# A change to a kernel

A Trainium2 kernel in raw Bass. Each change is traced through the code before it is run; then its result is given, and at the end why.

## The inputs

From the reference program:

~~~python
kernel_name = 'mk_gnn_resnorm_d4_gnn_r64_6934a2'
~~~

The reference program's inputs, by name, type and shape:

~~~text
x: float32 [100000, 64]
src: int32 [50000]
dst: int32 [50000]
edge_weight: float32 [50000]
edge_weight1: float32 [50000, 1]
L0_gnn_W0: float32 [6, 64, 128]
L0_gnn_b0: float32 [128]
L0_gnn_W1: float32 [6, 128, 64]
L0_gnn_b1: float32 [64]
L1_gnn_W_sl: float32 [64, 64]
L1_gnn_b_sl: float32 [64]
L1_gnn_W_sr: float32 [64, 64]
L1_gnn_Wg_l: float32 [64, 256]
L1_gnn_bg_l: float32 [256]
L1_gnn_Wg_r: float32 [64, 256]
L1_gnn_bg_r: float32 [256]
L1_gnn_att: float32 [4, 64]
L1_gnn_b_gat: float32 [64]
L1_gnn_gamma: float32 [64]
L1_gnn_beta: float32 [64]
L2_gnn_W: float32 [64, 64]
L2_gnn_root: float32 [64, 64]
L2_gnn_bias: float32 [64]
L3_gnn_W: float32 [64, 256]
L3_gnn_att_src: float32 [4, 64]
L3_gnn_att_dst: float32 [4, 64]
L3_gnn_bias: float32 [256]
L3_gnn_dense_w: float32 [256, 64]
L3_gnn_dense_b: float32 [64]
~~~

## The kernel

This version passes the check below. Parts that the changes do not touch are left out, as marked.

~~~python
import concourse.bass as bass
from concourse import mybir
from concourse.alu_op_type import AluOpType as ALU
from contextlib import ExitStack
F32 = mybir.dt.float32
I32 = mybir.dt.int32
ACT = mybir.ActivationFunctionType
AX = mybir.AxisListType
N = 100000
E = 50000
D = 64
HID = 128
# ... lines 13 to 16 left out
C = T + 1
K8 = 8
NG = C // K8
# ... lines 20 to 22 left out
CB = N
XW = D + 2
XL = D + HEADS
RING = 6
# ... lines 27 to 36 left out
        self.handle, self.base = handle, base
    def __call__(self, n):
        return self.handle, self.base + n
class Paced:
    def __init__(self, steps):
        self.steps = steps
        self.number = next(steps, None)
    def to(self, n):
        while self.number is not None and self.number < n:
            self.number = next(self.steps, None)
    def end(self):
        self.to(1 << 30)
class Staggered:
    def __init__(self, chains, apart):
        self.chains, self.apart = [Paced(c) for c in chains], apart
    def to(self, n):
        while True:
            at = [(c.number + i * self.apart, i) for i, c in enumerate(self.chains) if c.number is not None]
            if not at or min(at)[0] >= n:
                return
            c = self.chains[min(at)[1]]
            c.to(c.number + 1)
    def end(self):
        self.to(1 << 30)
# ... lines 61 to 68 left out
def bass_gnn_resnorm(nc, x, src, dst, edge_weight, edge_weight1, W0, b0, W1, b1, W_sl, b_sl, W_sr, Wg_l, bg_l,
# ... lines 70 to 79 left out
    def dram(name, shape, dt=F32):
        return nc.dram_tensor(name, shape, dt, kind="Internal").ap()
    def sb(ctx, name, shape, dt=F32):
        named[name] = named.get(name, 0) + 1
        return ctx.enter_context(nc.sbuf_tensor(f"{name}_{named[name]}", shape, dt))
# ... lines 85 to 90 left out
    x1, x2 = (dram(n, (CB + RP, D)) for n in ("x1", "x2"))
    hh, x3 = (dram(n, (CB + RP, XL)) for n in ("h_sage", "x3"))
    srows = dram("head_sums", (RP, W4))
    hs_t = dram("source_features", (RP, D))
    PS = [stack.enter_context(nc.psum_tensor(f"bank{b}", [P, 512], F32)) for b in range(8)]
# ... lines 96 to 129 left out
    def weights():
        chain, loaded, spread = sem("chain", 67), sem("weights_loaded", 0), sem("weights_spread", 0)
        with ExitStack() as ctx:
# ... lines 133 to 160 left out
            def load_weights(e):
                def put(o, i_):
                    made.append(1)
                    e.dma_start(o, i_).then_inc(loaded.handle, 16)
# ... lines 165 to 203 left out
            with nc.Block() as block:
                @block.sync
                def _(e):
# ... lines 207 to 225 left out
                def _(e):
# ... lines 227 to 232 left out
                def _(e):
# ... lines 234 to 265 left out
                def _(e):
# ... lines 267 to 276 left out
                    e.wait_ge(*loaded(16 * LOADS))
# ... lines 278 to 327 left out
    class Work:
        def __init__(self, ctx, tag, steps, rounds, banks, names, outs, held=None, loads=1, wide=()):
            lanes = len(banks)
            self.steps, self.rounds, self.bank, self.held = steps, rounds, banks, held
            self.mine = [sum(l in self.lanes(r) for r in range(rounds)) for l in range(lanes)]
            self.chain = [sem(f"{tag}_chain{l}", steps * n) for l, n in enumerate(self.mine)]
            self.loaded = [sem(f"{tag}_loaded{l}", 16 * loads * n) for l, n in enumerate(self.mine)]
            self.stored = [[sem(f"{tag}_stored{b}{l}", 16 * k * n) for l, n in enumerate(self.mine)]
                           for b, k in enumerate(outs)]
            self.outs = outs
            self.buf = {n: [sb(ctx, f"{tag}_{n}{l}", [P, 512]) for l in range(lanes)] for n in names}
            self.out = [[sb(ctx, f"{tag}_out{b}{l}", [P, K8 * (XL if b in wide else D)]) for l in range(lanes)]
                        for b in range(len(outs))]
        def lanes(self, r):
            n = len(self.bank)
            return range(n) if self.held is None else range(min(n, self.held - n * r))
        def at(self, r, l, n):
            return self.chain[l](r * self.steps + n)
        def n(self, r, n):
            return r * self.steps + n
        def b(self, name, l):
            return self.buf[name][l][:, :]
    def turn_tensor(e, W, r, n, src_ap, loaded=False):
        yield W.n(r, n)
        for l in W.lanes(r):
            if loaded:
                e.wait_ge(*W.loaded[l](16 * (r + 1)))
# ... lines 355 to 358 left out
    def piece(W, name):
        return lambda l, q: W.buf[name][l][:, q * P:(q + 1) * P]
    def turn_scalar(e, W, r, n, into):
        yield W.n(r, n + 1)
        for l in W.lanes(r):
            e.wait_ge(*W.at(r, l, n + 1))
            e.copy(W.b(into, l), W.bank[l][0][:, :]).then_inc(W.chain[l].handle, 1)
    def unturn_vector(e, W, r, n, b, u=0):
        yield W.n(r, n + 1)
        for l in W.lanes(r):
            e.wait_ge(*W.at(r, l, n + 1))
            e.wait_ge(*W.stored[b][l](16 * (r * W.outs[b] + u)))
            e.tensor_copy(W.out[b][l][:, :], W.bank[l][0][:, :]).then_inc(W.chain[l].handle, 1)
    def unturn_sync(e, W, r, n, b, to):
        yield W.n(r, n)
        for l in W.lanes(r):
            e.wait_ge(*W.at(r, l, n))
            table, rows_ = to(l, r)
            e.dma_start(table, W.out[b][l][0:rows_, :]).then_inc(W.stored[b][l].handle, 16)
    def unturn_parts_tensor(e, W, r, n, name, w):
        yield W.n(r, n)
        for l in W.lanes(r):
            e.wait_ge(*W.at(r, l, n))
            for q in range(4):
                two = W.buf[name][l][:, q * P:(q + 1) * P]
                e.matmul(W.bank[l][1][:, q * 4 * HEADS:(q + 1) * 4 * HEADS], two, wts[w][:], start=True, stop=True)
                m = e.transpose(W.bank[l][0][:, q * P:(q + 1) * P], two, ident[:])
            m.then_inc(W.chain[l].handle, 1)
    def unturn_parts_vector(e, W, r, n, b, keep=None):
        yield W.n(r, n + 1)
        for l in W.lanes(r):
            e.wait_ge(*W.at(r, l, n + 1))
            e.wait_ge(*W.stored[b][l](16 * r * W.outs[b]))
            to = W.out[b][l][:].rearrange("p (k d) -> p k d", d=XL)
            parts = W.bank[l][1][:, 0:K8 * 2 * HEADS].rearrange("p (k h) -> p k h", k=K8)
            if keep is not None:
                e.tensor_copy(keep(r, l), parts)
            e.tensor_copy(to[:, :, 0:D], W.bank[l][0][:, :].rearrange("p (k d) -> p k d", d=D))
            e.tensor_copy(to[:, :, D:XL], parts[:, :, 0:HEADS]).then_inc(W.chain[l].handle, 1)
# ... lines 398 to 404 left out
    def act(e, W, r, n, o, i_, func, b=None, v=None, scale=1.0):
# ... lines 406 to 424 left out
    def norm_tensor(e, W, r, n, y, centred=False):
# ... lines 426 to 428 left out
        yield from mm(e, W, r, n + 1, 0, [(wts["mean"][:], "tmp")])
    def norm_scalar(e, W, r, n, y, centred=False):
        if centred:
            yield from act(e, W, r, n, "tmp", y, ACT.Square)
        else:
            yield from act(e, W, r, n + 1, "tmp", None, ACT.Square, b=1)
            n += 1
        yield from act(e, W, r, n + 2, "tmp", None, ACT.Ln, b=0, v=eps_col)
        yield from act(e, W, r, n + 3, "tmp", "tmp", ACT.Exp, scale=-0.5)
    def norm_vector(e, W, r, n, o, y, centred=False, affine=False):
        n += 4 if centred else 5
        yield W.n(r, n)
        for l in W.lanes(r):
            e.wait_ge(*W.at(r, l, n))
            c = W.b(y, l) if centred else W.bank[l][1][:, :]
            e.tensor_tensor(W.b(o, l), c, W.b("tmp", l), ALU.mult).then_inc(W.chain[l].handle, 1)
# ... lines 445 to 458 left out
    def gat_vector(e, W, r, n, o, xT):
# ... lines 460 to 465 left out
        yield from stt(e, W, r, n + 10, "a", "a", -1.0, xT, ALU.add, ALU.add)
        yield from norm_vector(e, W, r, n + 11, o, "a")
    def stores_end(e, W):
        for l in range(len(W.bank)):
            for b, n in enumerate(W.outs):
                e.wait_ge(*W.stored[b][l](16 * n * W.mine[l]))
# ... lines 472 to 475 left out
    def dense_load(e, W, r):
        at, n = node_rows(DENSE_LANES * r + W.place)
        e.dma_start(W.buf["in"][0][0:n, :], x[at:at + n * K8, :].rearrange("(p k) d -> p (k d)", k=K8)
                    ).then_inc(W.loaded[0].handle, 16)
    def dense_sync(e, W, lo, hi):
        def into(tab):
            def rows_at(l, r):
                at, n = node_rows(DENSE_LANES * r + W.place)
                return tab[at:at + n * K8, :].rearrange("(p k) d -> p (k d)", k=K8), n
# ... lines 485 to 488 left out
        for r in range(lo, hi):
            if r + 1 < W.rounds:
# ... lines 491 to 493 left out
            for b, n, tab in ((0, U1 + 3, x1), (1, U2 + 2, hh), (2, U3 + 3, x2), (3, U4 + 2, x3), (0, U5 + 2, out)):
                yield from unturn_sync(e, W, r, n, b, into(tab))
    def turn_and_mm(e, W, r, n, name, w):
        yield W.n(r, n)
        e.wait_ge(*W.at(r, 0, n))
        for q in range(4):
            e.transpose(W.bank[0][0][:, q * P:(q + 1) * P], W.buf[name][0][:, q * P:(q + 1) * P], ident[:])
        e.matmul(W.bank[0][1][:, :], w, W.b(name, 0), start=True, stop=True).then_inc(W.chain[0].handle, 1)
    def dense_tensor(e, W, lo, hi):
        for r in range(lo, hi):
# ... lines 504 to 506 left out
            e.matmul(W.bank[0][1][:, :], wts["w00"][:, 0, :], W.b("xT", 0), start=True, stop=True)
            e.matmul(W.bank[0][0][:, :], wts["w00"][:, 1, :], W.b("xT", 0), start=True, stop=True).then_inc(W.chain[0].handle, 1)
# ... lines 509 to 514 left out
            yield from turn_and_mm(e, W, r, U3, "xT", wts["bd_l2root"][:])
# ... lines 516 to 519 left out
            yield from turn_tensor(e, W, r, U5, piece(W, "xT"))
    def dense_scalar(e, W, lo, hi):
        for r in range(lo, hi):
            yield from turn_scalar(e, W, r, T0, "xT")
# ... lines 524 to 535 left out
    def dense_vector(e, W, lo, hi):
        for r in range(lo, hi):
# ... lines 538 to 543 left out
            yield from tt(e, W, r, Y + 3, "a", "a", "xT", ALU.add)
# ... lines 545 to 547 left out
            yield from gat_vector(e, W, r, GM + 1, "xT", "yT")
            yield from unturn_vector(e, W, r, U3, 2)
            yield from tt(e, W, r, N3 - 1, "a", "a", "xT", ALU.add)
            yield from norm_vector(e, W, r, N3, "yT", "a")
            yield from unturn_parts_vector(e, W, r, U4, 3)
            yield from norm_vector(e, W, r, L3 + 2, "xT", "a", True)
            yield from unturn_vector(e, W, r, U5, 0, 1)
    ring, of_first, weighted, sums = [], [], [], []
    def stage_buffers(ctx):
# ... lines 557 to 559 left out
        sums[:] = [sb(ctx, f"sums{i}", [P, K8, D]) for i in range(3)]
    heads_bank = PS[4]
    def columns(tab, g, base=0):
        return tab[base:base + RP, :].rearrange("(p c) d -> p c d", c=C)[:, g * K8:(g + 1) * K8, :]
    def in_slots(n, per):
        return [sum(per(g) for g in range(i, NG, n)) for i in range(n)]
    class Stage:
        def __init__(self, table, top, index, weight, kind, k=0):
            self.table, self.top, self.index, self.weight, self.kind, self.k = table, top, index, weight, kind, k
            self.placed = kind == "placed"
# ... lines 570 to 574 left out
            self.added = sem("added", NG if kind in ("up", "mean") else 0)
            if kind in ("placed", "hop", "up"):
                self.stored = [sem(f"rows_stored{i}", 16 * n) for i, n in enumerate(in_slots(3, lambda g: 1))]
# ... lines 578 to 584 left out
    def gather(e, tab, index, into, top):
        return e.indirect_dma_start(out=into, out_offset=None, in_=tab,
                                    in_offset=bass.IndirectOffsetOnAxis(ap=index, axis=0), bounds_check=top,
                                    oob_is_err=False)
    def stage_gpsimd(e, st):
        for g in range(NG):
# ... lines 591 to 594 left out
            for k in range(tiles(g)):
                t = g * K8 + k
                into = ring[g % RING][:, k, 0:XW if st.placed else D]
                gather(e, st.table, st.index[:, t:t + 1], into, st.top).then_inc(st.gathered[g % RING].handle, 16)
# ... lines 599 to 608 left out
    def feed_vector(e, st, g, wd=None):
# ... lines 610 to 627 left out
        t = g * K8 + k
        m = st.rows_of(g) if st.weight is None else weighted[g % 2][:]
        if k == 0 and st.weight is not None:
            e.wait_ge(*st.weighed(g + 1))
        if t == 0:
            e.tensor_copy(s[:, 0, :], m[:, 0, :]).then_inc(st.summed.handle, 1)
            return
        e.wait_ge(*st.summed(t))
        b = s[:, k - 1, :] if k else s_before[:, K8 - 1, :]
        e.scalar_tensor_tensor(s[:, k, :], b, go[:, t:t + 1], m[:, k, :], ALU.mult, ALU.add).then_inc(st.summed.handle, 1)
    def fix_vector(e, st, s):
# ... lines 639 to 667 stand in the diff
                yield from unturn_parts_tensor(e, W, j, n, "aT", "lpair")
                yield from own_tensor(e, W, j, n + 2)
            else:
                yield from mm(e, W, j, 4, 1, [(wts["bd_l2root"][:], "xT"), (wts["bd_l2w"][:], "aT")])
                yield from norm_tensor(e, W, j, 7, "a")
                yield from unturn_parts_tensor(e, W, j, n, "aT", "g3pair")
    def mean_scalar(e, W, kind):
        for j in range(W.rounds):
            yield from turn_scalar(e, W, j, 0, "xT")
            yield from turn_scalar(e, W, j, 2, "aT")
            if kind == "h":
                yield from act(e, W, j, 5, "aT", None, ACT.Identity, b=1, v=wts["v_bsl"])
                yield from own_scalar(e, W, j, ROWS_OUT[kind] + 2)
            else:
                yield from act(e, W, j, 5, "a", None, ACT.Relu, b=1, v=wts["v_bl2"])
                yield from norm_scalar(e, W, j, 7, "a")
    def mean_vector(e, W, kind):
        for j in range(W.rounds):
            if kind == "x3":
                yield from tt(e, W, j, 6, "a", "a", "xT", ALU.add)
                yield from norm_vector(e, W, j, 7, "aT", "a")
            yield from unturn_parts_vector(e, W, j, ROWS_OUT[kind], 0, W.keep)
            if kind == "h":
                yield from own_vector(e, W, j, ROWS_OUT[kind] + 2)
    def own_tensor(e, W, r, n):
        for a in range(2):
            half, m = slice(a * D, (a + 1) * D), n + 6 * a
            yield W.n(r, m)
            for l in W.lanes(r):
                e.wait_ge(*W.at(r, l, m))
                for c in range(2):
                    i = e.matmul(W.bank[l][c][:, :], wts["glown"][half, c * P:(c + 1) * P], W.buf["aT"][l][half, :],
# ... lines 700 to 708 left out
            for l in W.lanes(r):
                e.wait_ge(*W.at(r, l, m + 4))
                for q in range(4):
                    i = e.transpose(W.bank[l][1][:, q * HEADS:(q + 1) * HEADS], W.buf["lin"][l][0:HEADS, q * P:(q + 1) * P],
                                    ident[0:HEADS, 0:HEADS])
                i.then_inc(W.chain[l].handle, 1)
    def own_scalar(e, W, r, n):
        for a in range(2):
# ... lines 717 to 724 left out
            for l in W.lanes(r):
                e.wait_ge(*W.at(r, l, m + 3))
                e.activation(W.buf["lin"][l][0:HEADS, :], W.bank[l][0][0:HEADS, :], ACT.Identity,
                             bias=wts["v_lin"][0:HEADS, 0:1]).then_inc(W.chain[l].handle, 1)
    def own_vector(e, W, r, n):
        for a in range(2):
            yield W.n(r, n + 6 * a + 5)
            for l in W.lanes(r):
                e.wait_ge(*W.at(r, l, n + 6 * a + 5))
                e.tensor_copy(W.keep_own(r, l)[:, a::2, :], W.bank[l][1][:, 0:4 * HEADS].rearrange("p (q h) -> p q h", h=HEADS)
                              ).then_inc(W.chain[l].handle, 1)
    def paced_sums(e, st, g, s, s_before, steps, lo, hi):
        for k in range(tiles(g)):
            sum_vector(e, st, g, k, s, s_before)
# ... lines 739 to 772 stand in the diff
        with ExitStack() as ctx:
            stage_buffers(ctx)
            wd = sb(ctx, "w_times_dis", [P, C])
            w = sb(ctx, "w", [P, C])
            own = sb(ctx, "own_place", [P, C, 2])
            xs = [sb(ctx, f"x_placed{i}", [P, K8, XW]) for i in range(3)]
            cat = [sb(ctx, f"cat{i}", [P, HOPS + 1, K8, D]) for i in range(2)]
            turned_t = [sb(ctx, f"conv_in{i}", [P, 512]) for i in range(3)]
            hid = [sb(ctx, f"hidden{i}", [P, 512]) for i in range(2)]
            ybuf = [sb(ctx, f"conv_out{i}", [P, HOPS + 1, K8, D]) for i in range(2)]
            y_in = [ybuf[0][:, i, :, :] for i in range(3)]
# ... lines 784 to 789 left out
            d, dnext, one, l_, dw, dc, rw, rc, rr, deg, cnt, _, r_, ipt, irest, sc = scratch[0:16]
# ... lines 791 to 798 left out
            V = {n: i + 1 for i, n in enumerate(
                "cleared floats masks tests scans links turned ends carry filled sums counts over kept rooted roots "
# ... lines 801 to 804 left out
            dense = [Work(ctx, f"dense{l}", DENSE_STEPS, len(range(l, DB, DENSE_LANES)), [two],
                          ("in", "xT", "yT", "a", "b", "tmp"), (2, 1, 1, 1), wide=(1, 3))
                     for l, two in enumerate(((PS[0], PS[1]), (PS[2], PS[3]), (PS[5], PS[6])))]
            for l, W in enumerate(dense):
                W.place = l
# ... lines 810 to 825 left out
            y_got = [[sem(f"y_loaded{i}", 16 * n) for i, n in enumerate(in_slots(3, lambda g: 1))] for _ in ups]
# ... lines 827 to 833 left out
            def early(slot):
                return (slot + 1) / SLOTS * (EARLY * DENSE_STEPS + 2 * APART)
            def late(slot):
                return EARLY * DENSE_STEPS + (slot + 1) / LATE * ((dense[0].rounds - EARLY) * DENSE_STEPS + 2 * APART)
            def early_steps(of, e):
                return Staggered([of(e, W, 0, EARLY) for W in dense], APART)
            def late_steps(of, e):
                return Staggered([of(e, W, EARLY, W.rounds) for W in dense], APART)
# ... lines 842 to 859 left out
            def conv_turn(e, g, m):
# ... lines 861 to 866 left out
                two = cat[g % 2][:, m, :, :].rearrange("p k d -> p (k d)")
                for q in range(4):
                    t = e.transpose(PS[n % 2][:, q * P:(q + 1) * P], two[:, q * P:(q + 1) * P], ident[:])
                t.then_inc(conv["turned"].handle, 1)
            def conv_mult(e, g, m):
# ... lines 872 to 875 left out
                for a in range(2):
                    half = slice(a * D, (a + 1) * D)
                    t = e.matmul(PS[2 + a][:, :], wts["w0pair"][half, m, :], turned_t[n % 3][half, :], start=m == 0, stop=m == HOPS)
# ... lines 879 to 908 left out
            def conv_out_scalar(e, g):
                e.wait_ge(*y_put[g % 2](16 * K6 * (g // 2)))
                for k in range(0, K8, 2):
                    into, of = y_columns(g, k)
                    e.wait_ge(*conv["product"](K8 * g + k + 1))
                    e.copy(into, of).then_inc(conv["out_a"].handle, 1)
            def conv_out_vector(e, g):
                e.wait_ge(*y_put[g % 2](16 * K6 * (g // 2)))
                for k in range(1, K8, 2):
                    into, of = y_columns(g, k)
                    e.wait_ge(*conv["product"](K8 * g + k + 1))
                    e.tensor_copy(into, of).then_inc(conv["out_v"].handle, 1)
# ... lines 921 to 940 left out
            def x1_scale(e, g):
                e.wait_ge(*rooted(g + 1))
                e.wait_ge(*ups[-1].stored[g % 3](16 * (g // 3)))
                e.tensor_tensor(o_buf[g % 3], v_buf[g % 2], over(rs[g % 2][:], D), ALU.mult).then_inc(ups[-1].added.handle, 1)
            def x1_rows(e, g):
# ... lines 946 to 949 left out
                if g >= 2:
                    e.wait_ge(*ups[-1].added(g - 1))
                e.tensor_tensor(v, sums[g % 3][:], y_in[g % 3], ALU.add).then_inc(x1v.handle, 1)
# ... lines 953 to 967 left out
            with nc.Block() as block:
                @block.gpsimd
                def _(e):
# ... lines 971 to 978 left out
                    for st, before in zip(in_order, [None] + in_order):
# ... lines 980 to 982 left out
                        elif before is not None:
                            for i in range(3):
                                e.wait_ge(*before.stored[i](16 * in_slots(3, lambda g: 1)[i]))
                        stage_gpsimd(e, st)
                @block.sync
                def _(e):
# ... lines 989 to 1014 left out
                    for g in range(NG):
# ... lines 1016 to 1021 left out
                        e.dma_start(columns(xc, g), ring[i][:, :, 0:D]).then_inc(xc_put[i].handle, 16)
                        steps.to(early(g - 1))
                    for g in range(NG):
                        steps.to(early(NG + g - 1))
                    for n, st in enumerate(hops):
                        for g in range(NG):
                            e.wait_ge(*st.ended(g))
                            e.dma_start(columns(hop[n + 1], g), sums[g % 3][:]).then_inc(st.stored[g % 3].handle, 16)
                            steps.to(early((2 + n) * NG + g - 1))
                    steps.end()
                    def cat_load(g):
                        if g >= 2:
                            e.wait_ge(*conv["turned"](6 * (g - 1)))
                        for m in range(HOPS):
                            e.dma_start(cat[g % 2][:, m, :, :], columns(hop[m], g)).then_inc(cat_in[g % 2].handle, 16)
                    def y_store(g):
                        e.wait_ge(*conv["out_a"](4 * (g + 1)))
                        e.wait_ge(*conv["out_v"](4 * (g + 1)))
                        for k in range(HOPS + 1):
                            e.dma_start(columns(ytab[k], g), ybuf[g % 2][:, k, :, :]).then_inc(y_put[g % 2].handle, 16)
                    for i in range(3):
                        e.wait_ge(*hops[-1].stored[i](16 * in_slots(3, lambda g: 1)[i]))
# ... lines 1044 to 1053 left out
                    for n, st in enumerate(ups):
                        def y_load(g):
                            if g >= 3 and st.k:
                                e.wait_ge(*st.added(g - 2))
                            elif g >= 3:
                                e.wait_ge(*x1v(7 * (g - 3) + 4))
                            elif n:
                                e.wait_ge(*ups[n - 1].added(NG))
                            e.dma_start(y_in[g % 3], columns(ytab[st.k], g)).then_inc(y_got[n][g % 3].handle, 16)
                            if st.k == 0:
                                e.dma_start(xc_in[g % 3], columns(xc, g)).then_inc(xc_in_got[g % 3].handle, 16)
                        y_load(0)
                        y_load(1)
                        for g in range(NG):
                            if g + 2 < NG:
                                y_load(g + 2)
                            if st.k:
                                e.wait_ge(*st.added(g + 1))
                                e.dma_start(columns(utab[st.k], g), o_buf[g % 3]).then_inc(st.stored[g % 3].handle, 16)
                                steps.to(late(n * NG + g - 1))
                            elif g:
                                e.wait_ge(*st.added(g))
                                e.dma_start(columns(x1, g - 1, CB), o_buf[(g - 1) % 3]).then_inc(st.stored[(g - 1) % 3].handle, 16)
                        if st.k == 0:
                            e.wait_ge(*st.added(NG))
                            e.dma_start(columns(x1, NG - 1, CB), o_buf[(NG - 1) % 3]).then_inc(st.stored[(NG - 1) % 3].handle, 16)
                        elif st.k == 1:
                            steps.end()
                    for W in dense:
                        stores_end(e, W)
                    for i in range(3):
                        e.wait_ge(*ups[-1].stored[i](16 * in_slots(3, lambda g: 1)[i]))
                @block.tensor
                def _(e):
                    e.wait_ge(*iv(V["masks"]))
                    e.matmul(PS[5][:, 0:P], ones[:], diag[:], start=True, stop=True).then_inc(it.handle, 1)
                    e.wait_ge(*iv(V["links"]))
                    e.transpose(PS[6][:, 0:P], link[:], ident[:]).then_inc(it.handle, 1)
                    e.wait_ge(*iv(V["ends"]))
                    e.matmul(PS[7][:, 0:2], link[:], tails, start=True, stop=True)
                    e.matmul(PS[7][:, 2:4], linkT[:], heads, start=True, stop=True).then_inc(it.handle, 1)
                    steps = early_steps(dense_tensor, e)
                    for g in range(2 * NG):
                        steps.to(early(g))
                    for n, st in enumerate(hops):
# ... lines 1099 to 1105 stand in the diff
                    for W in dense:
                        e.wait_ge(*W.at(EARLY - 1, 0, DENSE_STEPS))
                    for g in range(1, NG):
                        stage_tensor(e, top, g - 1, hops[-1])
                        if g == NG - 1:
                            stage_tensor(e, top, g, None)
                            carry_tensor(e, top, cat[g % 2][:, HOPS, :, :])
                        conv_tensor(e, g - 1)
                    conv_tensor(e, NG - 1)
                    conv_out(e, NG - 1)
                    e.wait_ge(*conv["out_a"](4 * NG))
                    e.wait_ge(*conv["out_v"](4 * NG))
                    steps = late_steps(dense_tensor, e)
                    for n, st in enumerate(ups):
                        for g in range(NG):
# ... lines 1121 to 1127 stand in the diff
                @block.scalar
                def _(e):
                    e.wait_ge(*iv(V["kept"]))
                    e.activation(r_[:, 0:T], r_[:, 0:T], ACT.Sqrt).then_inc(ia.handle, 1)
                    e.preload_act_table_set("natural_log_exp_and_others")
                    steps = early_steps(dense_scalar, e)
                    steps.end()
                    for g in range(NG):
                        conv_scalar(e, g)
                    conv_out_scalar(e, NG - 1)
                    steps = late_steps(dense_scalar, e)
                    steps.end()
# ... lines 1140 to 1147 left out
                def _(e):
# ... lines 1149 to 1219 left out
                    e.wait_ge(*iv(V["sums"]))
# ... lines 1221 to 1248 left out
                    for g in range(2 * NG):
                        steps.to(early(g))
                    for n, st in enumerate(hops):
                        for g in range(NG):
                            slot = (2 + n) * NG + g
                            feed_vector(e, st, g, wd)
                            e.wait_ge(*st.stored[g % 3](16 * (g // 3)))
                            paced_sums(e, st, g, sums[g % 3], sums[(g - 1) % 3], steps, early(slot - 1), early(slot))
                        if n == 0:
# ... lines 1258 to 1261 left out
                            e.scalar_tensor_tensor(rw[:, 0:T], d[:, 0:T], float(CB), dw[:, 0:T], ALU.add,
# ... lines 1263 to 1267 left out
                    steps.end()
                    none = Paced(iter(()))
                    for g in range(NG):
# ... lines 1271 to 1273 left out
                        paced_sums(e, top, g, cat[g % 2][:, HOPS, :, :], cat[(g - 1) % 2][:, HOPS, :, :], none, 0, 0)
# ... lines 1275 to 1282 left out
                    for n, st in enumerate(ups):
                        for g in range(NG):
                            slot = n * NG + g
# ... lines 1286 to 1288 left out
                            if g >= 3 and st.k:
                                e.wait_ge(*st.added(g - 2))
                            elif g >= 3:
                                e.wait_ge(*x1v(7 * (g - 3) + 1))
                            if st.k:
                                paced_sums(e, st, g, sums[g % 3], sums[(g - 1) % 3], steps, late(slot - 1), late(slot))
                                e.wait_ge(*st.ended(g))
                                e.wait_ge(*y_got[n][g % 3](16 * (g // 3 + 1)))
                                e.wait_ge(*st.stored[g % 3](16 * (g // 3)))
                                e.tensor_tensor(o_buf[g % 3], sums[g % 3][:], y_in[g % 3], ALU.add).then_inc(st.added.handle, 1)
                                continue
                            paced_sums(e, st, g, sums[g % 3], sums[(g - 1) % 3], none, 0, 0)
                            if g:
                                x1_scale(e, g - 1)
                            x1_rows(e, g)
                        if st.k == 1:
                            steps.end()
                    x1_spread(e, NG - 1)
                    x1_scale(e, NG - 1)
    def mean_stage(kind, tab, into, parts, own_part=None):
# ... lines 1309 to 1339 stand in the diff
        e.wait_ge(*fv(FILL["packed"]))
        e.matmul(bank[:, 0:H2], link_end[:], own[:, :, T], start=True, stop=True).then_inc(ft.handle, 1)
    def fill_vector(e, fv, ft, parts, own_part, own, fill, last, bank, lg):
        p = lambda a, b: parts[:, :, a:b].rearrange("p c h -> p h c")
        n = slice(0, T)
        e.tensor_copy(own[:, 0:HEADS, :], p(HEADS, H2))
        e.tensor_tensor(own[:, HEADS:, :], p(0, HEADS), p(HEADS, H2), ALU.add).then_inc(fv.handle, 1)
        e.wait_ge(*fv(FILL["own"]))
        if own_part is None:
            e.scalar_tensor_tensor(own[:, HEADS:, :], own[:, HEADS:, :], 0.2, own[:, HEADS:, :], ALU.mult,
                                   ALU.max).then_inc(fv.handle, 1)
        else:
            e.tensor_tensor(own[:, HEADS:, :], own[:, HEADS:, :], own_part[:].rearrange("p c h -> p h c"),
# ... lines 1353 to 1369 left out
    def logits2(parts, own_part, lg):
# ... lines 1371 to 1379 left out
        with ExitStack() as ctx:
# ... lines 1381 to 1389 left out
            lanes = [{n: sb(ctx, f"quad_{n}{l}", [P, 512]) for n in ("turned", "z0", "z1", "lin")} for l in range(2)]
# ... lines 1391 to 1393 left out
            def at(l, r, n):
                return chain[l](8 * r + n)
            def got_all(i):
                return got[i % RING](16 * sum(tiles(g) for g in ORDER[i % RING:i + 1:RING]))
            def of(i, l):
                return pair[i % RING][:, 4 * l:4 * l + 4, :]
            def quads_tensor(e, l):
                for i in range(NG):
# ... lines 1402 to 1421 left out
                    for q in range(4):
                        m = e.transpose(bank(l, 1)[:, q * HEADS:(q + 1) * HEADS], lanes[l]["lin"][0:HEADS, q * P:(q + 1) * P],
                                        ident[0:HEADS, 0:HEADS])
                    m.then_inc(chain[l].handle, 1)
            def quads_scalar(e, l):
                for i in range(NG):
# ... lines 1428 to 1437 left out
                    e.activation(lanes[l]["lin"][0:HEADS, :], bank(l, 0)[0:HEADS, :], ACT.Identity,
                                 bias=wts["v_lin"][0:HEADS, 0:1]).then_inc(chain[l].handle, 1)
            def quad_vector(e, i, l):
# ... lines 1441 to 1447 left out
                e.tensor_tensor(sums4[l][:, 0:n, :], of(i, l)[:, 0:n, P:PW], own[:, 0:HEADS, c].rearrange("p h c -> p c h"),
# ... lines 1449 to 1475 left out
            with nc.Block() as block:
                @block.sync
                def _(e):
                    def load(i):
                        if i >= 2:
                            e.wait_ge(*masked(i - 1))
                        e.dma_start(node[i % 2][:], columns(hh, ORDER[i], CB)[:, :, 0:D]).then_inc(node_in[i % 2].handle, 16)
                    e.dma_start(fixrow[:], columns(hh, NG - 1, CB)[:, K8 - 1, 0:D]).then_inc(fixed_in.handle, 16)
                    load(0)
                    load(1)
                    for i in range(NG):
                        g = ORDER[i]
                        e.wait_ge(*got_all(i))
                        e.dma_start(columns(hs_t, g)[:, 0:tiles(g), :], pair[i % RING][:, 0:tiles(g), D:P]
# ... lines 1490 to 1495 left out
                def _(e):
                    e.wait_ge(*last_moved(1))
                    for i in range(NG):
# ... lines 1499 to 1504 left out
                        for k in range(tiles(g)):
                            t = g * K8 + k
                            gather(e, hh, comb[:, t:t + 1], pair[i % RING][:, k, D:PW], CB + RP - 1).then_inc(got[i % RING].handle, 16)
                @block.tensor
                def _(e):
# ... lines 1510 to 1512 left out
                    Staggered([quads_tensor(e, l) for l in range(2)], 4).end()
                @block.scalar
                def _(e):
                    Staggered([quads_scalar(e, l) for l in range(2)], 4).end()
                @block.vector
                def _(e):
# ... lines 1519 to 1528 left out
                    fill_vector(e, fv, ft, parts, own_part, own, fill, last, PS[7], lg)
# ... lines 1530 to 1534 left out
    def logits3(parts, lg):
# ... lines 1536 to 1539 left out
        with ExitStack() as ctx:
# ... lines 1541 to 1547 left out
            with nc.Block() as block:
                @block.sync
                def _(e):
                    for g in range(NG):
                        e.wait_ge(*got_all(g))
                        e.dma_start(columns(hs_t, g)[:, 0:tiles(g), :], rows_[g % RING][:, 0:tiles(g), 0:D]
# ... lines 1554 to 1557 left out
                def _(e):
                    for g in range(NG):
# ... lines 1560 to 1562 left out
                        for k in range(tiles(g)):
                            t = g * K8 + k
                            gather(e, x3, comb[:, t:t + 1], rows_[g % RING][:, k, :], CB + RP - 1).then_inc(got[g % RING].handle, 16)
                @block.tensor
                def _(e):
                    fill_tensor(e, fv, ft, own, PS[0])
                @block.vector
                def _(e):
                    fill_vector(e, fv, ft, parts, None, own, fill, last, PS[0], lg)
# ... lines 1572 to 1581 left out
    def softmax_terms(lg, tiny):
# ... lines 1583 to 1586 left out
        with ExitStack() as ctx:
# ... lines 1588 to 1598 left out
            with nc.Block() as block:
                @block.tensor
                def _(e):
# ... lines 1602 to 1609 left out
                def _(e):
# ... lines 1611 to 1613 left out
                def _(e):
# ... lines 1615 to 1683 left out
    def attend(tab, v2, lg):
# ... lines 1685 to 1698 left out
        with ExitStack() as ctx:
            lanes = [Work(ctx, f"attend{l}", STEPS, n, [banks[l]], ("raw1", "xT", "aT", "a", "b", "tmp", "gt0", "gt1"),
                          (1 if v2 else 0,)) for l, n in enumerate(in_slots(LANES, lambda g: 1))]
            hs = [sb(ctx, f"features{i}", [P, K8, D]) for i in range(LANES)]
            raw = [W.buf["raw1"][0][:].rearrange("p (k d) -> p k d", k=K8) for W in lanes]
# ... lines 1704 to 1713 left out
            def at(g, n):
                return lanes[g % LANES].at(g // LANES, 0, n)
            def turned_in(g):
                return at(g, 12)
            def rows_tensor(e, l):
                W = lanes[l]
                for j in range(W.rounds):
                    g = LANES * j + l
                    yield from turn_tensor(e, W, j, 0, piece(W, "raw1"), True)
                    yield W.n(j, 2)
                    e.wait_ge(*ended(g + 1))
                    for i in range(4):
                        q, c = i // 2, i % 2
                        def part(l_, n):
                            lo = n * 2 * W4 + q * W4 + c * P
                            return O[g % 5][:].rearrange("p k d -> p (k d)")[:, lo:lo + P]
                        yield from turn_tensor(e, W, j, 2 + 3 * i, part)
# ... lines 1731 to 1733 left out
                        if i == 3 and not v2:
                            m = e.matmul(W.bank[0][1][:, :], wts["center"][:], W.b("xT", 0), start=False, stop=True)
# ... lines 1736 to 1740 left out
                    yield from turn_tensor(e, W, j, LAST, piece(W, "aT"))
            def rows_scalar(e, l):
                W = lanes[l]
                for j in range(W.rounds):
                    yield from turn_scalar(e, W, j, 0, "xT")
# ... lines 1746 to 1754 left out
                    if v2:
                        e.wait_ge(*W.stored[0][0](16 * j))
# ... lines 1757 to 1759 left out
            def rows_vector(e, l):
                W = lanes[l]
                for j in range(W.rounds):
                    if v2:
                        yield from gat_vector(e, W, j, HD, "aT", "xT")
                    else:
                        yield from norm_vector(e, W, j, HD + 1, "aT", "a", True)
            def steps_of(rows_, e):
                return Staggered([rows_(e, l) for l in range(LANES)], APART)
            def due(slot, part):
                return (slot + part - 1.2) * APART
            with nc.Block() as block:
                @block.sync
                def _(e):
                    def load(g):
# ... lines 1775 to 1777 left out
                        e.dma_start(hs[l][:, 0:tiles(g), :], columns(hs_t, g)[:, 0:tiles(g), :]).then_inc(got[l].handle, 16)
                        if v2:
                            if g >= LANES:
                                e.wait_ge(*owned(g - LANES + 1))
                            e.dma_start(mine[l], columns(tab, g, CB)[:, :, 0:D]).then_inc(mine_in[l].handle, 16)
                    def load_raw(g):
# ... lines 1784 to 1787 left out
                        e.dma_start(raw[l], columns(x1 if v2 else tab, g, CB)[:, :, 0:D]).then_inc(lanes[l].loaded[0].handle, 16)
                    def store(g):
                        W = lanes[g % LANES]
                        e.wait_ge(*at(g, STEPS))
                        e.dma_start(columns(x2, g, CB), W.out[0][0][:].rearrange("p (k d) -> p k d", k=K8)
                                    ).then_inc(W.stored[0][0].handle, 16)
# ... lines 1794 to 1797 left out
                    for g in range(NG):
                        n = tiles(g)
                        e.wait_ge(*summed(g * K8 + n - 1))
                        e.dma_start(columns(srows, g), S[g % LANES][:]).then_inc(kept[g % LANES].handle, 16)
# ... lines 1802 to 1807 left out
                    if v2:
                        for g in range(NG - 4, NG):
                            store(g)
                        for W in lanes:
                            stores_end(e, W)
                @block.gpsimd
                def _(e):
# ... lines 1815 to 1836 left out
                def _(e):
                    steps = steps_of(rows_vector, e)
                    e.memset(head[:], 0.0).then_inc(cleared.handle, 1)
                    for g in range(NG):
# ... lines 1841 to 1848 left out
                        steps.to(due(g, 0.2))
                        for k in range(n):
# ... lines 1851 to 1859 left out
                            if k == 3:
                                steps.to(due(g, 0.4))
                        steps.to(due(g, 0.6))
                        if g >= 5:
                            e.wait_ge(*turned_in(g - 5))
                        e.wait_ge(*(mine_in[l](16 * (g // LANES + 1)) if v2 else lanes[l].loaded[0](16 * (g // LANES + 1))))
                        e.tensor_tensor(heads_of(o[:]), each_head(mine[l], K8), per_head(lg[:, HEADS:, c0:c0 + K8], K8),
                                        ALU.mult).then_inc(owned.handle, 1)
                        steps.to(due(g, 0.8))
# ... lines 1869 to 1877 left out
                        steps.to(due(g, 1))
                    steps.end()
                @block.scalar
                def _(e):
                    steps_of(rows_scalar, e).end()
                @block.tensor
                def _(e):
                    steps = steps_of(rows_tensor, e)
                    steps.to(due(NG - 1, 0.8))
                    e.wait_ge(*summed(T - 1))
                    e.matmul(PS[4][:, 0:W4], link[:], S[(NG - 1) % LANES][:, K8 - 2, :], start=True, stop=True).then_inc(carried.handle, 1)
                    steps.end()
    def layer(kind, tab, into):
        v2 = kind == "h"
        with ExitStack() as ctx:
            lg = sb(ctx, "logits", [P, H2, C])
            with ExitStack() as inner:
                parts = sb(inner, "parts_of_row", [P, C, H2])
                if v2:
                    own_part = sb(inner, "own_part_of_row", [P, C, HEADS])
                    mean_stage(kind, tab, into, parts, own_part)
                    logits2(parts, own_part, lg)
                else:
                    mean_stage(kind, tab, into, parts)
                    logits3(parts, lg)
            softmax_terms(lg, 0.0 if v2 else 1e-16)
            attend(into, v2, lg)
    with nc.allow_non_contiguous_dma(reason="small weights, a few columns"):
# ... lines 1906 to 1914 left out
def kernel(**inputs):
# ... lines 1916 to 1921 left out
    for name in _INS:
        a = _np.ascontiguousarray(inputs[name])
        arrays[f"in_{name}_dram"] = a
        args.append(nc.dram_tensor(f"in_{name}_dram", a.shape, _mybir.dt.from_np(a.dtype), kind="ExternalInput").ap())
    args.append(nc.dram_tensor("out_0_dram", (N, D), _mybir.dt.float32, kind="ExternalOutput").ap())
# ... lines 1927 to 1929 left out
~~~

## The check

Each version is built for the chip and then run in the instruction-level simulator with its race detector on. The run must end, and the outputs must be finite and agree with the reference within bounds. A version can fail by a data race, a semaphore race, a deadlock, NaN or inf, wrong values, a read of memory that it has not written, or a refusal by the build. The simulator fills memory that was never written with NaN and refuses most reads of bytes that still belong to an earlier tile. The race detector takes semaphore waits and drains, with what follows from them, as order. Queue order serves between TensorE's matmuls and transposes, except in the row-tile case below; on another engine it does not order a compute instruction's write after an earlier compute instruction's read, whatever the distance. It also counts as data races, when nothing orders them, two engines on one PSUM bank and 32-partition quadrant, reads included; two matmuls from different row tiles of one tiling mode into one bank and quadrant; and two Pool instructions in which different Q7 cores both read or both write the same 16 partitions, the cores being counted from each operand's start partition. A wait on an engine's compute instruction covers its earlier compute instructions. Most reads of SBUF or PSUM bytes last written under another tensor's name are refused, padding included.

## Change 1, to the kernel above

~~~diff
--- before.py
+++ after.py
@@ -639,29 +639,28 @@
         e.wait_ge(*st.carried(1))
         e.tensor_reduce(s[:, K8 - 1, :], heads_bank[:, :].rearrange("p (k d) -> p d k", d=D), AX.X,
                         ALU.add).then_inc(st.fixed.handle, 1)
+    MEAN_LANES = 3
     MEAN_STEPS = {"h": 20, "x3": 15}
     ROWS_OUT = {"h": 6, "x3": 13}
-    def mean_load(e, W, tab, g):
-        j, l = g // 2, g % 2
-        if j:
-            e.wait_ge(*W.at(j - 1, l, 1))
-        e.dma_start(W.buf["raw1"][l][:].rearrange("p (k d) -> p k d", k=K8), columns(tab, g, CB)
-                    ).then_inc(W.loaded[l].handle, 16)
+    def mean_load(e, lanes, tab, g):
+        r, W = g // MEAN_LANES, lanes[g % MEAN_LANES]
+        if r:
+            e.wait_ge(*W.at(r - 1, 0, 1))
+        e.dma_start(W.buf["raw1"][0][:].rearrange("p (k d) -> p k d", k=K8), columns(tab, g, CB)
+                    ).then_inc(W.loaded[0].handle, 16)
     def mean_sync(e, W, kind, tab):
         n = ROWS_OUT[kind] + 2
-        for j in range(W.rounds):
-            yield W.n(j, n)
-            for l in W.lanes(j):
-                e.wait_ge(*W.at(j, l, n))
-                e.dma_start(columns(tab, 2 * j + l, CB), W.out[0][l][:].rearrange("p (k d) -> p k d", k=K8)
-                            ).then_inc(W.stored[0][l].handle, 16)
+        for r in range(W.rounds):
+            yield W.n(r, n)
+            e.wait_ge(*W.at(r, 0, n))
+            e.dma_start(columns(tab, MEAN_LANES * r + W.place, CB), W.out[0][0][:].rearrange("p (k d) -> p k d", k=K8)
+                        ).then_inc(W.stored[0][0].handle, 16)
     def mean_tensor(e, W, st, kind):
         n = ROWS_OUT[kind]
         for j in range(W.rounds):
             yield from turn_tensor(e, W, j, 0, piece(W, "raw1"), True)
             yield W.n(j, 2)
-            for l in W.lanes(j):
-                e.wait_ge(*st.added(2 * j + l + 1))
+            e.wait_ge(*st.added(MEAN_LANES * j + W.place + 1))
             yield from turn_tensor(e, W, j, 2, piece(W, "raw2"))
             if kind == "h":
                 yield from mm(e, W, j, 4, 1, [(wts["bd_sr"][:], "xT"), (wts["bd_sl"][:], "aT")])
@@ -739,34 +738,39 @@
             steps.to(lo + (hi - lo) * (k + 1) // K8)
         if g == NG - 1:
             fix_vector(e, st, s)
-    def means_sync(e, W, kind, tab, into):
-        steps, half = Paced(mean_sync(e, W, kind, into)), W.steps / 2
+    def mean_steps(of, lanes):
+        return Staggered([of(W) for W in lanes], lanes[0].steps / MEAN_LANES)
+    def mean_due(W, slot, part):
+        return (slot + part - 1.2) * W.steps / MEAN_LANES
+    def means_sync(e, lanes, kind, tab, into):
+        steps = mean_steps(lambda W: mean_sync(e, W, kind, into), lanes)
         for g in range(NG):
-            mean_load(e, W, tab, g)
-            steps.to(int((g - 1) * half))
+            mean_load(e, lanes, tab, g)
+            steps.to(mean_due(lanes[0], g - 1, 0))
         steps.end()
-        stores_end(e, W)
-    def means_tensor(e, st, W, kind):
-        steps, half = Paced(mean_tensor(e, W, st, kind)), W.steps / 2
+        for W in lanes:
+            stores_end(e, W)
+    def means_tensor(e, st, lanes, kind):
+        steps = mean_steps(lambda W: mean_tensor(e, W, st, kind), lanes)
         for g in range(NG):
             if g:
                 stage_tensor(e, st, g - 1, None)
-            steps.to(int((g - 1) * half))
+            steps.to(mean_due(lanes[0], g, 0))
         stage_tensor(e, st, NG - 1, None)
         carry_tensor(e, st, sums[(NG - 1) % 3])
         steps.end()
-    def means_vector(e, st, W, kind):
-        steps, half = Paced(mean_vector(e, W, kind)), W.steps / 2
+    def means_vector(e, st, lanes, kind):
+        steps = mean_steps(lambda W: mean_vector(e, W, kind), lanes)
         for g in range(NG):
-            j, l = g // 2, g % 2
+            r, W = g // MEAN_LANES, lanes[g % MEAN_LANES]
             feed_vector(e, st, g)
             if g >= 3:
                 e.wait_ge(*st.added(g - 2))
-            paced_sums(e, st, g, sums[g % 3], sums[(g - 1) % 3], steps, int((g - 2) * half), int((g - 1) * half))
+            paced_sums(e, st, g, sums[g % 3], sums[(g - 1) % 3], steps, mean_due(W, g, 0), mean_due(W, g, g < NG - 1))
             e.wait_ge(*st.ended(g))
-            if j:
-                e.wait_ge(*W.at(j - 1, l, 3))
-            e.tensor_tensor(W.buf["raw2"][l][:].rearrange("p (k d) -> p k d", k=K8), sums[g % 3][:],
+            if r:
+                e.wait_ge(*W.at(r - 1, 0, 3))
+            e.tensor_tensor(W.buf["raw2"][0][:].rearrange("p (k d) -> p k d", k=K8), sums[g % 3][:],
                             over(rcnt[:, g * K8:(g + 1) * K8], D), ALU.mult).then_inc(st.added.handle, 1)
         steps.end()
     def main():
@@ -1099,7 +1103,7 @@
                         for g in range(NG):
                             if g:
                                 stage_tensor(e, st, g - 1, hops[n - 1] if n else None)
-                            steps.to(early((2 + n) * NG + g))
+                            steps.to(early((2 + n) * NG + g - 0.2))
                         stage_tensor(e, st, NG - 1, None)
                         carry_tensor(e, st, sums[(NG - 1) % 3])
                     steps.end()
@@ -1121,7 +1125,7 @@
                             if g:
                                 stage_tensor(e, st, g - 1, ups[n - 1] if n else top)
                             if st.k:
-                                steps.to(late(n * NG + g))
+                                steps.to(late(n * NG + g - 0.2))
                         stage_tensor(e, st, NG - 1, None)
                         carry_tensor(e, st, sums[(NG - 1) % 3])
                     steps.end()
@@ -1309,31 +1313,34 @@
         with ExitStack() as ctx:
             stage_buffers(ctx)
             st = Stage(tab, CB + RP - 1, comb, None, "mean")
-            W = Work(ctx, "rows", MEAN_STEPS[kind], (NG + 1) // 2, [(PS[0], PS[1]), (PS[2], PS[3])],
-                     ("raw1", "raw2", "xT", "aT") + (("z0", "z1", "lin") if kind == "h" else ("a", "tmp")), (1,), NG, wide=(0,))
-            def keep(r, l):
-                at = (2 * r + l) * K8
-                return parts[:, at:at + K8, :]
-            def keep_own(r, l):
-                at = (2 * r + l) * K8
-                return own_part[:, at:at + K8, :]
-            W.keep, W.keep_own = keep, keep_own
+            names = ("raw1", "raw2", "xT", "aT") + (("z0", "z1", "lin") if kind == "h" else ("a", "tmp"))
+            lanes = [Work(ctx, f"rows{l}", MEAN_STEPS[kind], len(range(l, NG, MEAN_LANES)), [two], names, (1,), wide=(0,))
+                     for l, two in enumerate(((PS[0], PS[1]), (PS[2], PS[3]), (PS[5], PS[6])))]
+            for l, W in enumerate(lanes):
+                W.place = l
+                def keep(r, _, l=l):
+                    at = (MEAN_LANES * r + l) * K8
+                    return parts[:, at:at + K8, :]
+                def keep_own(r, _, l=l):
+                    at = (MEAN_LANES * r + l) * K8
+                    return own_part[:, at:at + K8, :]
+                W.keep, W.keep_own = keep, keep_own
             with nc.Block() as block:
                 @block.gpsimd
                 def _(e):
                     stage_gpsimd(e, st)
                 @block.sync
                 def _(e):
-                    means_sync(e, W, kind, tab, into)
+                    means_sync(e, lanes, kind, tab, into)
                 @block.tensor
                 def _(e):
-                    means_tensor(e, st, W, kind)
+                    means_tensor(e, st, lanes, kind)
                 @block.scalar
                 def _(e):
-                    Paced(mean_scalar(e, W, kind)).end()
+                    mean_steps(lambda W: mean_scalar(e, W, kind), lanes).end()
                 @block.vector
                 def _(e):
-                    means_vector(e, st, W, kind)
+                    means_vector(e, st, lanes, kind)
     H2 = 2 * HEADS
     FILL = {n: i + 1 for i, n in enumerate("own packed inside ended carried filled taken".split())}
     def fill_tensor(e, fv, ft, own, bank):
~~~

### Trace

1. The hunks, in order.
- mean_load, mean_sync and mean_tensor: one two-lane `Work` becomes three one-lane `Work`s. Chunk g maps to lane g%3, round g//3.
- means_sync, means_tensor and means_vector: pacing by `half` becomes `Staggered` with apart = steps/3, with thresholds from `mean_due`.
- main: the tensor thresholds become `early(... - 0.2)` and `late(... - 0.2)`.
- mean_stage: the third lane adds banks PS[5] and PS[6], one set of SBUF buffers, and chain/loaded/stored semaphores. `keep` and `keep_own` are rebound per lane.

2. Shapes. The columns hold C = T+1. E = 50000 over 128 gives T = 391, so C = 392 and NG = 49 (the T line is left out, but E and K8 fit this). Rounds are 17, 16 and 16. `keep` starts at (3r+l)*8; the last is r=16, l=0, giving 384..391, inside C. `l=l` binds each lane, and the call `keep(r, l)` puts its second argument into `_`, so lane 0 of the `Work` does not overwrite the default. No column is skipped or repeated.

3. Semaphore totals. With held=None, `lanes(r)` is range(1), so `mine` is `[rounds]`. The chain is declared steps*rounds, loaded 16*rounds and stored 16*rounds. For "h" the steps are 0 to 7 for rows and 8 to 19 for `own_*` (8+6+5 = 19), 20 in all; "x3" ends at vector step 14, 15 in all. Declared totals equal the increments.

4. Is raw1 or raw2 overwritten early? raw1 for chunk g waits `W.at(r - 1, 0, 1)`, meaning tensor step 0 of chunk g-3 is complete. raw2 waits `W.at(r - 1, 0, 3)`, meaning tensor step 2 of g-3 is complete. Tensor reads raw2 only after `st.added(MEAN_LANES * j + W.place + 1)`, which for chunk g is added(g+1). The first trip g=0 needs added(1); the last, g=48, needs added(49) = NG. The two sides agree.

5. Output buffer. `unturn_parts_vector` waits stored(16*r) and sync waits at(8) or at(15). Only one store per lane is in flight, so one semaphore cannot be filled by two DMAs. Loads are likewise one at a time per lane, because step 0 waits for loaded before chain reaches 1.

6. PSUM. The three pairs are (0,1), (2,3) and (5,6). `heads_bank` is PS[4]. In main, dense lanes on the same pairs run beside `stage_tensor` and `carry_tensor`, so those helpers keep off 5 and 6 there. Their bodies are left out; nothing printed gives the mean stage another bank. Within a lane every access follows the chain, so two engines do not meet in a bank.

7. Deadlock between vector and tensor in the means? Let u = steps/3; chunk c step n sits at time c*u+n. Tensor iteration g issues `stage_tensor(g-1)`, then all steps below (g-1.2)u. Vector iteration g issues steps from (g-1.2)u up to at most (g-0.2)u between sums. For "h", chunk g-2 step 7 is at (g-0.95)u and needs tensor step 6 at (g-1.1)u, which tensor issues only in iteration g+1, after `stage_tensor(g)`. That is a cycle if `stage_tensor(g)` needs the sums of chunk g.

8. The waits of `stage_tensor` are left out. The list `of_first` is a buffer separate from `sums`, only `carry_tensor` is given `sums[...]`, and `stage_tensor` receives no sums tensor. That fits inputs made by `feed_vector(e, st, g)`, which runs before the sums. Then tensor iteration g+1 reaches exactly (g-0.2)u, equal to the vector's hi. For g = 48 the vector's hi becomes `mean_due(W, g, False)` = 46.8u, which is tensor's threshold in its last loop trip; afterwards tensor waits in `carry_tensor` for the last sums. The bounds match only under this reading; the unseen body stays a risk.

9. Does tensor in iteration g+1 block on `added`? Chunk g-1 step 2 is at (g-0.7)u for "h" and (g-0.6)u for "x3"; it needs added(g), incremented at the end of vector iteration g-1. Chunk g step 2 lies beyond (g-0.2)u. The vector's wait on at(r-1,0,3) concerns tensor time (g-2.7)u or (g-2.6)u, already issued. Both directions close.

10. Sync. Iteration g loads g, then runs stores below (g-2.2)u. For "h" that covers chunk g-4 and earlier (step 8 = 1.2u); for "x3", chunk g-6 and earlier (step 15 = 3u). Vector's reuse by chunk c in "x3" needs the store of c-3, issued in sync iteration c+3 after load(c+3), which waits step 0 of chunk c. That precedes vector step 14. No circle. Rounding at "x3" thresholds shifts at most the step on the boundary, whose predecessor is one full step earlier.

11. `paced_sums` floors `(hi - lo) * (k + 1) // K8`, so h steps advance at most 6 of 6.67; the remainder is picked up next trip or by `steps.end()`. `Staggered.to` accepts floats.

12. Main with -0.2. On non-last chunks tensor goes on to the next trip after `stage_tensor(g)`. On the last chunk, with 7 tiles, vector at k=5 asks at most slot-1+6/8 = slot-0.25, below tensor's slot-0.2. At k=6 all sums are issued, so `carry_tensor` can pass. Closed.

13. Late end: vector runs `steps.end()` after `st.k == 1`, while tensor's `steps.end()` comes after the k=0 stage, whose feeds vector has not made. Previously tensor reached late(LATE-1), the full span; now it stops 0.2 slot short. Are dense tensor steps left? The span ends at rounds*STEPS + 2*APART. About 98 blocks over three lanes give 33, 33, 32 rounds, so lane 1 ends last, with its U5 turn at least 2 steps plus one APART before that end. Even a full third lane would have 2 steps of slack, against 0.2 of a slot of a few steps. Constants are hidden, but the margin holds comfortably.

14. SBUF growth is seven 2 KiB buffers plus one out buffer, about 16 KiB; main and attend hold more buffers than this stage. The third lane's bytes are written in chain order before each read, under their own names.

15. Forecast: pass. The riskiest access is the vector's wait on tensor steps issued only after `stage_tensor(g)`; it is closed by `mean_due(W, g, g < NG - 1)` matching `mean_due(lanes[0], g, 0)`, given that the feed precedes the sums. A deadlock there is the leading alternative.

Verdict before the run: it passes the check (chance of passing: 83 in 100).

### Result

The version passed the check. It also gave the right result on a Trainium2 chip.

## Why change 1 passed

A near version deadlocked:

~~~text
DeadlockException: Deadlock detected!
simulate(): machine quiescent with 53 timeline(s) still parked — deadlock:
  core 0 I-55477: parked on SemWait { wait: SyncWait { sync_type: semaphore, id: 191, ant_name: Some("rows1_chain0"), wait_mode: sem_ge_imm, wait_value: Some(308), wait_reg: None }, receive_overhead_ns: 0 }
  core 0 I-57701: parked on SemWait { wait: SyncWait { sync_type: semaphore, id: 158, ant_name: Some("summed"), wait_mode: sem_ge_imm, wait_value: Some(4301), wait_reg: None }, receive_overhead_ns: 29 }
[cut]
~~~

From that version to this one:

~~~diff
--- before.py
+++ after.py
@@ -767,5 +767,5 @@
             if g >= 3:
                 e.wait_ge(*st.added(g - 2))
-            paced_sums(e, st, g, sums[g % 3], sums[(g - 1) % 3], steps, mean_due(W, g, 0), mean_due(W, g, 1))
+            paced_sums(e, st, g, sums[g % 3], sums[(g - 1) % 3], steps, mean_due(W, g, 0), mean_due(W, g, g < NG - 1))
             e.wait_ge(*st.ended(g))
             if r:
@@ -1104,5 +1104,5 @@
                             if g:
                                 stage_tensor(e, st, g - 1, hops[n - 1] if n else None)
-                            steps.to(early((2 + n) * NG + g))
+                            steps.to(early((2 + n) * NG + g - 0.2))
                         stage_tensor(e, st, NG - 1, None)
                         carry_tensor(e, st, sums[(NG - 1) % 3])
@@ -1126,5 +1126,5 @@
                                 stage_tensor(e, st, g - 1, ups[n - 1] if n else top)
                             if st.k:
-                                steps.to(late(n * NG + g))
+                                steps.to(late(n * NG + g - 0.2))
                         stage_tensor(e, st, NG - 1, None)
                         carry_tensor(e, st, sums[(NG - 1) % 3])
~~~

The change could most easily have broken at the last chunk of the mean stage. The rule comes from the code: between its sums, vector may wait only for steps that tensor issues before its own wait for those sums.

For vector's g < 48, tensor's trip g + 1 reaches `mean_due(lanes[0], g + 1, 0)`, which equals vector's bound `mean_due(W, g, 1)`, right after its `stage_tensor` call for chunk g. After g = 48 there is no next trip, and `carry_tensor` comes before `steps.end()`.

With "h", u = 20/3. Tensor stops at 46.8u = 312. The near version's `mean_due(W, g, 1)` gave 318.7. Vector's step 313 in lane 0 (chunk 45, the first `own_vector` copy) stands at 313, so it is asked for at k = 2 of 7 sums, where the floored threshold is 314. It needs tensor's step 312, at 312, which has not been issued, since `Staggered.to` stops at its bound. Vector's step 307 in lane 1 (chunk 46), at 313.7, is queued behind it, and the tensor step 306 that it needs, at 312.7, has not been issued either.

The message fits. The wait for 4301 = 11 × 391 is likely tensor in `carry_tensor`, wanting all 391 sums of an eleventh stage. The wait for `rows1_chain0` 308 = 15 × 20 + 8 is likely sync, waiting to store chunk 46. Vector's own wait, by this count for 313 on lane 0's chain, would lie in the cut part.

`mean_due(W, g, g < NG - 1)` makes both bounds 312 at g = 48, so vector finishes the sums first and the rest falls to `steps.end()`.

The trace in hindsight. The forecast was right. Steps 7 and 8 decided it: they compared the bounds and found that at g = 48 vector's bound drops to 46.8u, tensor's last threshold, before `carry_tensor`. The near run hung in just that place.



Step 8 rested on the unseen body of `stage_tensor`. The pass supports its reading that `stage_tensor(g)` does not need chunk g's sums. Steps 6, 12 and 13 also leaned on left-out lines: the helpers' banks, the waits of `carry_tensor`, and `LATE` with the dense constants. The pass settles that none of them fails here.

To carry over. When step chains are interleaved by thresholds on two engines, compare the bounds on the last trip too: no later trip issues the partner's steps there, and a tail wait such as `carry_tensor` comes before `steps.end()`.
